# A change to a kernel

A Trainium2 kernel in raw Bass. Each change is traced through the code before it is run; then its result is given, and at the end why.

## The inputs

From the reference program:

~~~python
kernel_name = 'mk_gnn_preln_d4_gnn_r8_bb0fb2'
~~~

The reference program's inputs, by name, type and shape:

~~~text
x: float32 [6250, 128]
src: int32 [100000]
dst: int32 [100000]
edge_attr_128: float32 [100000, 128]
L0_gnn_W: float32 [128, 128]
L0_gnn_att_src: float32 [128]
L0_gnn_att_dst: float32 [128]
L0_gnn_bias: float32 [128]
L1_gnn_Wq: float32 [4, 128, 128]
L1_gnn_Wk: float32 [4, 128, 128]
L1_gnn_gamma: float32 [512]
L1_gnn_beta: float32 [512]
L1_gnn_Wr: float32 [512, 128]
L1_gnn_br: float32 [512]
L1_gnn_Wo: float32 [128, 512]
L1_gnn_bo: float32 [128]
L2_gnn_W_node: float32 [128, 128]
L2_gnn_b_node: float32 [128]
L2_gnn_W_e1: float32 [128, 128]
L2_gnn_b_e1: float32 [128]
L2_gnn_W_e2: float32 [128, 128]
L2_gnn_b_e2: float32 [128]
L2_gnn_W_fc1: float32 [128, 128]
L2_gnn_b_fc1: float32 [128]
L2_gnn_W_fc2: float32 [128, 128]
L2_gnn_b_fc2: float32 [128]
L3_gnn_W1: float32 [128, 256]
L3_gnn_b1: float32 [256]
L3_gnn_W2: float32 [256, 128]
L3_gnn_b2: float32 [128]
~~~

## The kernel

This version passes the check below. Parts that the changes do not touch are left out, as marked.

~~~python
from contextlib import ExitStack
import numpy as np
import concourse.bass as bass
from concourse import mybir
P = 128
C = 8
RING = 4
RING0 = 16
SHARED = 8
RING1 = 10
ROUND, GATHERED = 5, 3
IN_SETUP, IN_TABLES, IN_MAXIMA = 14, 30, 20
# ... lines 13 to 16 left out
HEADS = 4
# ... lines 18 to 39 left out
    def __init__(self, eng, sem, before=0):
        self.eng, self.sem, self.before, self.n = eng, sem, before, 0
# ... lines 42 to 74 left out
    T, NP, N = k.T, k.NP, k.N
    with ExitStack() as ctx:
        sb = lambda n, s, d: ctx.enter_context(nc.sbuf_tensor(n, s, d))
        sem = lambda n: new_semaphore(nc, m, n)
# ... lines 79 to 89 left out
        chain = sem("su_chain")
# ... lines 91 to 93 left out
            def _(sp):
                sp.dma_start(dst_i[:], k.dram["dst_tl"]).then_inc(loaded, 16)
                sp.dma_start(first_i[:], k.dram["dst_first"].partition_broadcast(P)).then_inc(loaded, 16)
                sp.dma_start(last_i[:], k.dram["dst_last"].partition_broadcast(P)).then_inc(loaded, 16)
                sp.dma_start(lo_i[:], k.dram["src_el_t"]).then_inc(loaded, 16)
                sp.dma_start(hi_i[:], k.dram["src_el"]).then_inc(loaded, 16)
                sp.wait_ge(lo_ready, 1)
                sp.dma_start(k.dram["lo_dram"].rearrange("(p t) -> p t", p=P), lo_b[:]).then_inc(stored, 16)
                sp.wait_ge(stored, 16)
                sp.wait_ge(loaded, 80)
            @block.gpsimd
            def _(pool):
                pool.wait_ge(early.idx_loaded, 16)
                gather_straight(pool, k, m, early, k.table[0], 0, IN_SETUP)
# ... lines 108 to 149 left out
    edges = [k.NG * n // 4 for n in range(5)]
# ... lines 151 to 153 left out
def load_x(sp, k, m, x_from, x_loaded):
    for n, (first, last) in enumerate(slabs(k)):
        cols = slice(first * G4, last * G4)
        sp.dma_start(m.x[:, cols, :], x_from.rearrange("(n p) d -> p n d", p=P)[:, cols, :]).then_inc(x_loaded[n], 16)
# ... lines 158 to 168 left out
    NB, NG = k.NB, k.NG
# ... lines 170 to 173 left out
        sb = lambda n, s, d=F32: ctx.enter_context(nc.sbuf_tensor(name + n, s, d))
        sem = lambda n: new_semaphore(nc, m, name + n)
        ps = lambda n: ctx.enter_context(nc.psum_tensor(name + n, [P, 512], F32))
        mv, rstd, shift = sb("mv", [P, NB, 2]), sb("rstd", [P, NB]), sb("shift", [P, NB])
        h = [m.rows[r][:, G4:2 * G4, :] for r in range(4)]
        t_ps = [ps(f"t_ps{b}") for b in range(2)]
        chain, var_ready, std_ready, shift_ready = sem("chain"), sem("var_ready"), sem("std_ready"), sem("shift_ready")
        h_scalar, h_vector, h_raw, t_ready, t_free = sem("h_scalar"), sem("h_vector"), sem("h_raw"), sem("t_ready"), sem("t_free")
        stored = [sem(f"stored{r}") for r in range(4)]
        x_loaded = [sem(f"x_loaded{n}") for n in range(len(slabs(k)))]
# ... lines 184 to 247 left out
                def _(pool):
                    make_constants(pool, m, constants_chain, constants)
# ... lines 250 to 326 left out
    NG, NB = k.NG, k.NB
    with ExitStack() as ctx:
        sb = lambda n, s, d: ctx.enter_context(nc.sbuf_tensor("at_" + n, s, d))
        sem = lambda n: new_semaphore(nc, m, "at_" + n)
        ps = lambda n: ctx.enter_context(nc.psum_tensor("at_" + n, [P, 512], F32))
        wT = sb("wT", [P, P], F32)
        att = sb("att", [P, 2], F32)
        row = sb("row", [1, k.NP], F32)
# ... lines 335 to 339 left out
        copied, moved, chain, turned_ready = sem("copied"), sem("moved"), sem("chain"), sem("turned_ready")
        with nc.Block() as block:
            @block.sync
            def _(sp):
                sp.dma_start(wT[:], k.dram["W0T"]).then_inc(loaded, 16)
                sp.dma_start(att[:, 0:1], k.dram["att_src"].unsqueeze(1)).then_inc(loaded, 16)
                sp.dma_start(att[:, 1:2], k.dram["att_dst"].unsqueeze(1)).then_inc(loaded, 16)
                sp.wait_ge(copied, NG)
                sp.dma_start(k.dram["as_dram"].unsqueeze(0), row[:]).then_inc(moved, 16)
                sp.wait_ge(moved, 16)
                sp.dma_start(a[:], k.dram["as_dram"].rearrange("(b n) -> b n", n=P)).then_inc(moved, 16)
                sp.wait_ge(moved, 32)
            @block.gpsimd
            def _(pool):
                gather_straight(pool, k, m, early, k.table[0], IN_SETUP, IN_TABLES)
# ... lines 355 to 369 left out
            def _(act):
                for g in range(NG):
                    act.wait_ge(spread_ready, g + 1)
                    act.activation(ad[:, g * GN:(g + 1) * GN], d_ps[g % 2][:], ACT.Copy).then_inc(spread, 1)
# ... lines 374 to 391 left out
def lookup_phase(nc, k, m, s_el, early):
    NB, T = k.NB, k.T
# ... lines 394 to 396 left out
        sb = lambda n, s, d: ctx.enter_context(nc.sbuf_tensor("lu_" + n, s, d))
        sem = lambda n: new_semaphore(nc, m, "lu_" + n)
# ... lines 399 to 410 left out
            def _(sp):
                for t, d in ((m.dst_here, "dst_el"), (m.dst_beside[:, 0, :], "dst_before"), (m.dst_beside[:, 1, :], "dst_after")):
                    sp.dma_start(t[:] if d == "dst_el" else t, k.dram[d]).then_inc(early.dst_loaded, 16)
                def load(at):
                    sp.wait_ge(place_free, at.n + 1)
                    sp.dma_start(place[at.r][:], place_rows[:, ds(at.n * (L * P), L * P)]).then_inc(place_ready[at.r], 16)
                skewed(sp, steps, Item, [(0, load)])
            @block.gpsimd
            def _(pool):
                pool.sem_inc(masked_ready, 2)
                for n in range(steps):
                    pool.wait_ge(masked_ready, n + 1)
                    pool.tensor_tensor(away[n % 2][:], m.iota_f[:, 0:NB].unsqueeze(1).to_broadcast([P, L, NB]),
                                       m.src_hi[:, n * L:(n + 1) * L].unsqueeze(2).to_broadcast([P, L, NB]),
                                       ALU.subtract).then_inc(away_ready, 1)
                    gather_straight(pool, k, m, early, k.table[0], IN_SETUP + IN_TABLES + n, 1)
# ... lines 427 to 448 left out
            def _(pe):
                def product(at):
                    pe.wait_ge(onehot_ready, at.n + 1)
                    pe.wait_ge(masked_ready, at.n + 1)
                    for q in range(L):
                        for part in range(3):
                            ins = pe.matmul(block_ps[at.b][:, q, 0:NB], onehot[at.b][:, q * P:(q + 1) * P],
                                            m.as_part[:, part, :], start=(part == 0), stop=(part == 2))
                    ins.then_inc(block_ready, 1)
                skewed(pe, steps, Item, [(0, product)])
def segment_max_phase(nc, k, m, s_el, early):
    T = k.T
    TB, TAIL = T // P, T % P
    with ExitStack() as ctx:
        sb = lambda n, s, d: ctx.enter_context(nc.sbuf_tensor("sg_" + n, s, d))
        sem = lambda n: new_semaphore(nc, m, "sg_" + n)
# ... lines 465 to 474 left out
        t_ps = [[ctx.enter_context(nc.psum_tensor(f"sg_t_ps{n}_{half}", [P, 512], F32)) for half in range(2)] for n in range(3)]
        chain, cols_ready, lines_ready = sem("chain"), sem("cols_ready"), sem("lines_ready")
# ... lines 477 to 496 left out
            def _(pool):
                gather_straight(pool, k, m, early, k.table[0], IN_SETUP + IN_TABLES + T // (2 * C), IN_MAXIMA)
# ... lines 499 to 517 left out
            def _(act):
                for n in range(3):
                    act.wait_ge(turned, 2 * n + 2)
                    act.activation(m.tl[:, n, GN:T], t_ps[n][1][:, 0:T - GN], ACT.Copy).then_inc(taken, 1)
# ... lines 522 to 619 left out
    _, values = nc.values_load_multi_w_load_instructions(
        table[0:1, ds(chunk * C, C)], engines=(eng.engine,), min_val=0, max_val=k.N - 1 if most is None else most,
        skip_runtime_bounds_check_because="setup_phase bounds the bases, and takes this path only where the others fit")
# ... lines 623 to 631 left out
PARTS = 4
# ... lines 633 to 644 left out
    parts = len(landed)
# ... lines 646 to 658 left out
    early = Names()
    early.gathered = [[nc.alloc_semaphore(f"{name}gathered{r}_{q}") for q in range(PARTS)] for r in range(RING1)]
    early.idx_ready = nc.alloc_semaphore(name + "idx_ready")
    early.idx_seen = nc.alloc_semaphore(name + "idx_seen")
    early.all = sum(early.gathered, []) + [early.idx_ready, early.idx_seen]
    return early
def early_rows(nc, name, rows, begun):
    early = Names()
    early.rows, early.begun = rows, begun
    early.gathered = [[nc.alloc_semaphore(f"{name}gathered{r}_{q}") for q in range(2)] for r in range(len(rows))]
    early.idx_loaded, early.dst_loaded = nc.alloc_semaphore(name + "idx_loaded"), nc.alloc_semaphore(name + "dst_loaded")
    early.all = sum(early.gathered, []) + [early.idx_loaded, early.dst_loaded]
# ... lines 671 to 784 left out
def edge_resources(nc, m, ctx, name, onehots=2, early=None, onehot_width=CW):
    sb = lambda n, s, d: ctx.enter_context(nc.sbuf_tensor(name + n, s, d))
    sem = lambda n: new_semaphore(nc, m, name + n)
    s = Names()
    s.early = early
# ... lines 790 to 797 left out
    s.chain = sem("chain")
    return s, sb, sem
def onehot_view(s, wide, b):
    W = CW if wide else W_NARROW
# ... lines 802 to 806 left out
def onehot_of(v, m, s, chunk, w, b):
    W = W_NARROW if w is None else CW
# ... lines 809 to 816 left out
def attention_edges(nc, k, m, acc, ad, early):
    STEPS = C + 7
    with ExitStack() as ctx:
        s, sb, sem = edge_resources(nc, m, ctx, "e0_", early=early, onehot_width=W_NARROW)
# ... lines 821 to 833 left out
        with nc.Block() as block:
            @block.gpsimd
            def _(pool):
                gather_straight(pool, k, m, early, k.table[0], early.begun, len(s.rows) * C)
                both_paths(pool, m, lambda wide: gather_by_window(pool, k, m, s, k.table[0]) if wide
                           else gather_long_ring(pool, k, m, s, k.table[0]))
            @block.scalar
            def _(act):
                def p_of(at):
                    n, chunk, w, b = at.n, at.chunk, at.w, at.b
                    act.wait_ge(diff_ready, n + 1)
                    act.activation(pl[b][:, :, 0], diff[:], ACT.Exp).then_inc(p_ready, 1)
                clear_by_scalar(act, m, acc[:, 1, :]).then_inc(cleared, 1)
                both_paths(act, m, lambda wide: over_chunks(act, k, wide, p_of, RING if wide else len(s.rows)))
            @block.vector
            def _(v):
# ... lines 850 to 854 left out
                def path(wide):
                    W = CW if wide else W_NARROW
# ... lines 857 to 895 left out
            def _(pe):
                def path(wide):
                    W = CW if wide else W_NARROW
# ... lines 899 to 924 left out
    count, rest = rounds_of(k)
# ... lines 926 to 936 left out
def mixed_sum_edges(nc, k, m, name, table):
    NB, NC = k.NB, k.NC
# ... lines 939 to 943 left out
    rounds, rest = rounds_of(k)
# ... lines 945 to 947 left out
        sb = lambda n, s, d: ctx.enter_context(nc.sbuf_tensor(name + n, s, d))
        sem = lambda n: new_semaphore(nc, m, name + n)
        ps = lambda n, s: ctx.enter_context(nc.psum_tensor(name + n, s, F32))
        s = Names()
        acc = m.hT
        s.early, s.onehot_wide = None, None
# ... lines 954 to 984 left out
            def _(sp):
                sp.wait_ge(number_ready, 2)
                sp.dma_start(whole, table.rearrange("(n p) d -> p n d", p=P)).then_inc(whole_loaded, 16)
                sp.wait_ge(whole_loaded, 16)
# ... lines 989 to 1226 left out
def filter_edges(nc, k, m, acc):
    E = C * P
    SETUP = 15
    with ExitStack() as ctx:
        s, sb, sem = edge_resources(nc, m, ctx, "e2_")
# ... lines 1232 to 1255 left out
        with nc.Block() as block:
            @block.sync
            def _(sp):
                for t, d in ((w1, k.dram["We1T"]), (w2, k.dram["We2T"]), (b1, k.dram["b_e1"].unsqueeze(1)),
                             (b2, k.dram["b_e2"].partition_broadcast(3))):
                    sp.dma_start(t[:], d).then_inc(consts, 16)
                def load(at):
                    sp.wait_ge(z1_ready, at.n + 1)
                    sp.dma_start(edge[at.b][:], k.dram["edge_T"][:, ds(at.chunk * E, E)]).then_inc(edge_ready[at.b], 16)
                both_paths(sp, m, lambda wide: over_chunks(sp, k, wide, load))
                sp.wait_ge(consts, 64)
            @block.gpsimd
            def _(pool):
                both_paths(pool, m, lambda wide: gather_program(pool, k, m, s, k.table[2], wide))
            @block.tensor
            def _(pe):
# ... lines 1272 to 1276 left out
                def path(wide):
                    W = CW if wide else W_NARROW
                    def first_product(at):
                        pe.wait_ge(edge_ready[at.b], 16 * (at.pair + 1))
                        pe.wait_ge(z1_free, at.n + 1)
                        for half in range(2):
                            cols = slice(half * 512, (half + 1) * 512)
                            ins = pe.matmul(z1[:, cols], w1[:], edge[at.b][:, cols], start=True, stop=True)
                        ins.then_inc(z1_ready, 1)
                    def second_product(at):
# ... lines 1287 to 1291 left out
                        for t in range(C):
                            cols = slice(t * P, (t + 1) * P)
# ... lines 1294 to 1377 left out
def softmax_edges(nc, k, m, acc, shift_row, top, den, early):
    SHIFTS = 10
    with ExitStack() as ctx:
        s, sb, sem = edge_resources(nc, m, ctx, "e1_", onehots=1, early=early)
        s.rows = m.rows + [m.hT[:, n * C * P:(n + 1) * C * P].rearrange("p (t d) -> p t d", d=P) for n in range(RING1 - RING)]
        s.idx = [sb(f"idx{b}", [P, RING1 * C], I32) for b in range(2)]
        ps = lambda n: ctx.enter_context(nc.psum_tensor("e1_" + n, [P, 512], F32))
# ... lines 1385 to 1397 left out
        t_ps = [ps(f"t{n}") for n in range(2)]
# ... lines 1399 to 1404 left out
        col_ready, col_turned, top_row_ready, top_ready = sem("col_ready"), sem("col_turned"), sem("top_row_ready"), sem("top_ready")
        shifted, p_ready, weights_ready, weights_read = sem("shifted"), sem("p_ready"), sem("weights_ready"), sem("weights_read")
        start, windows, top_row_seen = sem("start"), sem("windows"), sem("top_row_seen")
        def shape(wide):
            W = CW if wide else W_NARROW
# ... lines 1410 to 1419 left out
            def _(sp):
                def load(at):
                    n, chunk, w, b = at.n, at.chunk, at.w, at.b
                    sp.wait_ge(key_free, n + 1)
                    sp.dma_start(key[b][:], k.dram["key_dram"][:, :, ds(chunk_window(sp, k, m, at), CW)]).then_inc(key_ready[b], 16)
                both_paths(sp, m, lambda wide: over_chunks(sp, k, wide, load))
            @block.gpsimd
            def _(pool):
                both_paths(pool, m, lambda wide: gather_windows_of_ring(pool, k, m, s, k.table[1]) if wide
                           else gather_ring(pool, k, m, s, k.table[1], RING))
# ... lines 1430 to 1630 left out
class Node:
    def __init__(self, nc, ctx, k, m, name):
        self.nc, self.ctx, self.k, self.m, self.name = nc, ctx, k, m, name
    def sb(self, n, shape, dt=F32):
        return self.ctx.enter_context(self.nc.sbuf_tensor(self.name + n, shape, dt))
    def ps(self, n):
        return self.ctx.enter_context(self.nc.psum_tensor(self.name + n, [P, 512], F32))
    def sem(self, n):
        return new_semaphore(self.nc, self.m, self.name + n)
# ... lines 1640 to 1643 left out
def attention_output(nc, k, m, acc, ad):
    NB, NG = k.NB, k.NG
    STEPS = 11
    LINES = 4
    with ExitStack() as ctx:
        a = Node(nc, ctx, k, m, "o0_")
        w, bias = a.sb("w", [P, P]), a.sb("bias", [P, P])
        lines, cols = a.sb("lines", [NB, LINES, P]), a.sb("cols", [P, LINES, NB])
        e, top, whole, share = a.sb("e", [P, 2, NB]), a.sb("top", [P, NB]), a.sb("whole", [P, NB]), a.sb("share", [P, 2, NB])
        lines_ps = a.ps("lines_ps")
        y_ps = [[a.ps(f"y{kind}_{b}") for b in range(3)] for kind in range(2)]
        loaded, lines_loaded, lines_ready, chain = a.sem("loaded"), a.sem("lines_loaded"), a.sem("lines_ready"), a.sem("chain")
        shifted, factors, biased = a.sem("shifted"), a.sem("factors"), a.sem("biased")
# ... lines 1657 to 1659 left out
        x_loaded = [a.sem(f"x_loaded{n}") for n in range(len(slabs(k)))]
        with nc.Block() as block:
            @block.sync
            def _(sp):
                for n, row in enumerate((acc[0:1, 1, :], acc[HALF:HALF + 1, 1, :], ad[0:1, :])):
                    sp.dma_start(k.dram["line_dram"][n:n + 1, :], row).then_inc(lines_loaded, 16)
                sp.dma_start(w[:], k.dram["W0"]).then_inc(loaded, 16)
                sp.dma_start(bias[:], k.dram["bias0"].partition_broadcast(P)).then_inc(loaded, 16)
                sp.dma_start(lines[:, 3, :], k.dram["as_dram"].rearrange("(b n) -> b n", n=P)).then_inc(loaded, 16)
                sp.wait_ge(lines_loaded, 48)
                sp.dma_start(lines[:, 0:3, :], k.dram["line_dram"].rearrange("q (b n) -> b q n", n=P)).then_inc(lines_loaded, 16)
                load_x(sp, k, m, k.dram["x_in"], x_loaded)
                sp.wait_ge(loaded, 48)
                sp.wait_ge(lines_loaded, 64)
            @block.gpsimd
            def _(pool):
                pool.wait_ge(loaded, 48)
                add_bias(pool, k, m, bias, x_loaded, biased)
# ... lines 1678 to 1696 left out
            def _(act):
                act.wait_ge(shifted, 1)
                act.activation(e[:], e[:], ACT.Exp).then_inc(factors, 1)
                act.wait_ge(chain, STEPS + 1)
# ... lines 1701 to 1709 left out
            def _(v):
                ch = Chain(v, chain)
                den, most, own_d, own_s = (cols[:, q, :] for q in range(LINES))
# ... lines 1713 to 1722 left out
                v.wait_ge(factors, 1)
# ... lines 1724 to 1727 left out
                v.tensor_tensor(share[:], e[:], whole[:].unsqueeze(1).to_broadcast([P, 2, NB]), ALU.mult).then_inc(chain, 1)
                v.wait_ge(chain, STEPS + 1)
# ... lines 1730 to 1735 left out
                for g in range(NG):
# ... lines 1737 to 1739 left out
                    for b in range(G4):
                        n = g * G4 + b
                        v.scalar_tensor_tensor(m.x[:, n, :], y_ps[0][g % 3][:, b * P:(b + 1) * P], share[:, 0, n:n + 1],
                                               m.x[:, n, :], ALU.mult, ALU.add).then_inc(half_done, 1)
# ... lines 1744 to 1749 left out
def key_phase(nc, k, m, acc, early):
    SCALE = float(P) ** -0.5
    with ExitStack() as ctx:
        a = Node(nc, ctx, k, m, "key_")
        wq, wk, pair = a.sb("wq", [P, HEADS, P]), a.sb("wk", [P, HEADS, P]), a.sb("pair", [P, HEADS, P])
# ... lines 1755 to 1762 left out
        with nc.Block() as block:
            @block.sync
            def _(sp):
                sp.dma_start(wq[:], k.dram["Wq"]).then_inc(loaded, 16)
                sp.dma_start(wk[:], k.dram["Wk"]).then_inc(loaded, 16)
                for g in range(k.NG):
                    sp.wait_ge(taken_low, 2 * (g + 1))
                    sp.wait_ge(taken_high, 2 * (g + 1))
                    sp.dma_start(k.dram["key_dram"][:, :, g * GN:(g + 1) * GN], out[g % OUTS][:]).then_inc(stored[g % OUTS], 16)
                for b in range(OUTS):
                    sp.wait_ge(stored[b], 16 * ((k.NG - b + OUTS - 1) // OUTS))
            @block.gpsimd
            def _(pool):
                first_turn(pool, k, m, early, k.table[1])
            @block.tensor
            def _(pe):
# ... lines 1779 to 1783 left out
                for g in range(k.NG):
                    for h in range(HEADS):
# ... lines 1786 to 1788 left out
                        pe.matmul(key_ps[(g * HEADS + h) % BANKS][:], pair[:, h, :], m.hT[:, g * GN:(g + 1) * GN], start=True, stop=True
                                  ).then_inc(key_ready, 1)
            @block.vector
            def _(v):
                v.wait_ge(pair_ready, 1)
                v.tensor_scalar(pair[:].rearrange("p h d -> p (h d)"), pair_ps[:], SCALE, None, ALU.mult).then_inc(pair_kept, 1)
                for g in range(k.NG):
# ... lines 1796 to 1800 left out
                    v.memset(acc[:, 0:2, g * GN:(g + 1) * GN], 0.0).then_inc(cleared, 1)
                v.wait_ge(cleared, 3 * k.NG)
            @block.scalar
            def _(act):
                for g in range(k.NG):
                    if g >= OUTS:
                        act.wait_ge(stored[g % OUTS], 16 * (g // OUTS))
                    for h in range(2, HEADS):
                        act.wait_ge(key_ready, HEADS * g + h + 1)
# ... lines 1810 to 1861 stand in the diff
        bo, gamma, beta, br = a.sb("bo", [P, P]), a.sb("gamma", [P, HEADS]), a.sb("beta", [P, HEADS]), a.sb("br", [P, HEADS])
        wro = a.sb("wro", [P, P])
# ... lines 1864 to 1873 stand in the diff
        join_chain, stats_chain, scaled, hn_ready, turned, gated = (
            a.sem(n) for n in ("join_chain", "stats_chain", "scaled", "hn_ready", "turned", "gated"))
# ... lines 1876 to 1897 stand in the diff
            def _(pool):
                pool.wait_ge(setup, 3)
# ... lines 1900 to 1905 stand in the diff
                    act.activation(rstd[g % 2][:], mv[:, :, 1], ACT.Sqrt, bias=m.eps[:]).then_inc(std_ready, 1)
                def normalize(g):
                    deviation(g)
                    act.wait_ge(scaled, g + 1)
                    for b in range(G4):
                        act.activation(heads[g % 2][:, b, :], heads[g % 2][:, b, :], ACT.Identity,
                                       bias=shift[g % 2][:, b:b + 1], scale=rstd[g % 2][:, b:b + 1]).then_inc(hn_ready, 1)
                def gate(g):
                    if g >= 1:
                        act.wait_ge(y_ready, g)
                    for h in range(HEADS):
                        act.wait_ge(turned, HEADS * g + h + 1)
                        act.activation(joined[h], t_ps[h % 2][:], ACT.Silu, bias=beta[:, h:h + 1],
                                       scale=gamma[:, h:h + 1]).then_inc(gated, 1)
                normalize(0)
                for g in range(NG):
                    act.preload_act_table_set("silu_and_others")
                    gate(g)
                    if g + 1 < NG:
# ... lines 1925 to 1936 stand in the diff
                            pe.wait_ge(heads_free, G4 * (g - 1) + b + 1)
                        at = slice((g * G4 + b) * P, (g * G4 + b + 1) * P)
                        for h in range(HEADS):
                            ins = pe.matmul(heads_ps[b][:, h * P:(h + 1) * P], acc[:, h, at], wq[:, h, :], start=True, stop=True)
# ... lines 1941 to 1946 stand in the diff
                        for b in range(G4):
                            ins = pe.transpose(t_ps[h % 2][:, b * P:(b + 1) * P], heads[g % 2][:, b, h * P:(h + 1) * P], m.ident[:])
# ... lines 1949 to 1954 stand in the diff
                        at = slice((g * G4 + b) * P, (g * G4 + b + 1) * P)
                        pe.matmul(y_ps[g % 2][:, b * P:(b + 1) * P], m.hT[:, at], wro[:], start=True, stop=False)
                        pe.wait_ge(gated, HEADS * (g + 1))
                        for h in range(HEADS):
# ... lines 1959 to 1966 stand in the diff
                        products(g + 2)
# ... lines 1968 to 1978 stand in the diff
                    for h in range(HEADS):
                        cols = slice(h * P, (h + 1) * P)
                        v.scalar_tensor_tensor(heads[g % 2][:, b, cols], heads_ps[b][:, cols], factor[:, n, h:h + 1],
                                               h_rows[g % 2][:, b, :], ALU.mult, ALU.add).then_inc(join_chain, 1)
                def measure(g, b):
                    n = g * G4 + b
# ... lines 1985 to 1989 left out
                def scale(g, between):
# ... lines 1991 to 1997 left out
                    ch.step(v.reciprocal(rstd[g % 2][:], rstd[g % 2][:]))
# ... lines 1999 to 2006 left out
                def to_x(g):
# ... lines 2008 to 2010 left out
                    v.tensor_tensor(x, x, y_ps[g % 2][:].rearrange("p (b d) -> p b d", b=G4), ALU.add).then_inc(y_taken, 1)
                def group(g, between=None):
                    v.wait_ge(h_rows_loaded[g % 2], 16 * (g // 2 + 1))
                    if g >= 2:
                        v.wait_ge(turned, HEADS * (g - 1))
                    join(g, 0)
                    join(g, 1)
                    measure(g, 0)
                    measure(g, 1)
                    join(g, 2)
                    join(g, 3)
# ... lines 2022 to 2028 stand in the diff
                        group(g + 1, before)
                    elif before is not None:
                        before()
                measure_x(NG - 2)
                to_x(NG - 1)
                measure_x(NG - 1)
                v.wait_ge(measured, G4 * NG)
def filter_output(nc, k, m, acc):
    NG = k.NG
    with ExitStack() as ctx:
        a = Node(nc, ctx, k, m, "o2_")
        w1, w2, b1, bias = a.sb("w1", [P, P]), a.sb("w2", [P, P]), a.sb("b1", [P, 1]), a.sb("bias", [P, P])
        low, top = [a.sb(f"low{b}", [P, GN]) for b in range(2)], [a.sb(f"top{b}", [P, GN]) for b in range(2)]
        mid = [a.sb(f"mid{b}", [P, GN]) for b in range(2)]
        z_ps, y_ps = [a.ps(f"z{b}") for b in range(2)], [a.ps(f"y{b}") for b in range(2)]
        loaded, biased, z_ready, abs_ready, exp_ready, low_ready = (
            a.sem(n) for n in ("loaded", "biased", "z_ready", "abs_ready", "exp_ready", "low_ready"))
        top_ready, mid_ready, y_ready, y_taken, measured = (a.sem(n) for n in ("top_ready", "mid_ready", "y_ready", "y_taken", "measured"))
        x_loaded = [a.sem(f"x_loaded{n}") for n in range(len(slabs(k)))]
        with nc.Block() as block:
            @block.sync
            def _(sp):
                for t, d in ((w1, k.dram["Wf1T"]), (w2, k.dram["Wf2T"]), (b1, k.dram["b_fc1"].unsqueeze(1)), (bias, k.dram["b_fc2"].partition_broadcast(P))):
                    sp.dma_start(t[:], d).then_inc(loaded, 16)
                load_x(sp, k, m, k.dram["x_dram"], x_loaded)
                sp.wait_ge(loaded, 64)
            @block.gpsimd
            def _(pool):
                pool.wait_ge(loaded, 64)
                add_bias(pool, k, m, bias, x_loaded, biased)
            @block.tensor
            def _(pe):
                pe.wait_ge(loaded, 64)
                def first(g):
                    if g >= 2:
                        pe.wait_ge(abs_ready, g - 1)
                        pe.wait_ge(top_ready, g - 1)
                    pe.matmul(z_ps[g % 2][:], w1[:], acc[:, g * GN:(g + 1) * GN], start=True, stop=True).then_inc(z_ready, 1)
# ... lines 2067 to 2080 left out
            def _(act):
                act.preload_act_table_set("natural_log_exp_and_others")
                act.wait_ge(loaded, 64)
                for g in range(NG):
# ... lines 2085 to 2088 left out
                    act.activation(t[:], z_ps[g % 2][:], ACT.Abs, bias=b1[:]).then_inc(abs_ready, 1)
                    act.activation(top[g % 2][:], z_ps[g % 2][:], ACT.Relu, bias=b1[:]).then_inc(top_ready, 1)
                    act.wait_ge(abs_ready, g + 1)
                    act.activation(t[:], t[:], ACT.Exp, scale=-1.0).then_inc(exp_ready, 1)
                    act.wait_ge(exp_ready, g + 1)
                    act.activation(t[:], t[:], ACT.Ln, bias=1.0).then_inc(low_ready, 1)
            @block.vector
            def _(v):
                v.wait_ge(loaded, 64)
                def middle(g):
                    v.wait_ge(low_ready, g + 1)
                    v.wait_ge(top_ready, g + 1)
                    if g >= 2:
                        v.wait_ge(y_ready, g - 1)
                    v.scalar_tensor_tensor(mid[g % 2][:], low[g % 2][:], -LOG2, top[g % 2][:], ALU.add, ALU.add).then_inc(mid_ready, 1)
# ... lines 2104 to 2106 left out
                def to_x(g):
# ... lines 2108 to 2110 left out
                    v.tensor_tensor(x, x, y_ps[g % 2][:].rearrange("p (b d) -> p b d", b=G4), ALU.add).then_inc(y_taken, 1)
# ... lines 2112 to 2121 left out
def perceptron_output(nc, k, m, x_to):
    with ExitStack() as ctx:
        a = Node(nc, ctx, k, m, "o3_")
        w1, w2, b1, bias = a.sb("w1", [P, 2 * P]), a.sb("w2", [P, 2, P]), a.sb("b1", [P, 2]), a.sb("bias", [P, P])
        mid = [a.sb(f"mid{b}", [P, 2, GN]) for b in range(2)]
        z_ps, y_ps = [[a.ps(f"z{b}_{half}") for half in range(2)] for b in range(2)], [a.ps(f"y{b}") for b in range(2)]
        loaded, z_ready, mid_ready, chain, y_ready, y_free = (
            a.sem(n) for n in ("loaded", "z_ready", "mid_ready", "chain", "y_ready", "y_free"))
        kept = a.sem("kept")
        with nc.Block() as block:
            @block.sync
            def _(sp):
                for t, d in ((w1, k.dram["W1"]), (w2, k.dram["W2"]), (b1, k.dram["b1"]), (bias, k.dram["b2"].partition_broadcast(P))):
                    sp.dma_start(t[:], d).then_inc(loaded, 16)
                sp.wait_ge(loaded, 64)
                def keep(at):
                    sp.wait_ge(y_free, at.n + 3)
                    sp.dma_start(x_to.rearrange("(n p) d -> p n d", p=P)[:, ds(at.n * G4, G4), :],
                                 m.x[:, ds(at.n * G4, G4), :]).then_inc(kept, 16)
                skewed(sp, k.NG, Item, [(0, keep)])
                sp.wait_ge(kept, 16 * k.NG)
            @block.tensor
            def _(pe):
# ... lines 2145 to 2151 left out
                def second(at):
                    pe.wait_ge(y_free, at.n + 1)
                    pe.wait_ge(mid_ready, 2 * at.n + 6)
                    for q in range(G4):
                        cols = slice(q * P, (q + 1) * P)
# ... lines 2157 to 2162 left out
            def _(act):
                act.wait_ge(loaded, 64)
                act.sem_inc(y_ready, 2)
                def relu(at):
                    act.wait_ge(y_ready, at.n + 1)
                    for half in range(2):
                        act.wait_ge(z_ready, 2 * at.n + half + 1)
                        act.activation(mid[at.b][:, half, :], z_ps[at.b][half][:], ACT.Relu, bias=b1[:, half:half + 1]
                                       ).then_inc(mid_ready, 1)
                skewed(act, k.NG, Item, [(0, relu)])
            @block.vector
            def _(v):
                v.wait_ge(loaded, 64)
                v.sem_inc(y_free, 2)
                def to_x(at):
                    ch = Chain(v, chain, at.n * 2)
                    v.wait_ge(y_ready, at.n + 3)
                    add_to_x(v, m, at.n, y_ps[at.b], bias, ch)
                    ch.close(2)
                    v.sem_inc(y_free, 1)
                skewed(v, k.NG, Item, [(-1, to_x)])
def build(nc, k):
    k.NC, k.NB, k.NG, k.NW = k.T // C, k.NP // P, k.NP // GN, k.NP // CW
    m = Names()
    m.semaphores = []
    def sbuf(ctx, name, shape, dt=F32):
        return ctx.enter_context(nc.sbuf_tensor("m_" + name, shape, dt))
    def nodes(ctx, layer):
        m.x = sbuf(ctx, f"x_{layer}", [P, k.NB, P])
    with ExitStack() as whole:
# ... lines 2193 to 2200 left out
        m.ident = sbuf(whole, "ident", [P, P])
        m.ones = sbuf(whole, "ones", [P, P])
# ... lines 2203 to 2206 left out
        m.hT = sbuf(whole, "hT", [P, k.NP])
        m.stats = m.rows[2][:, 0:G4, :].rearrange("p t d -> p (t d)")[:, 0:6 * k.NB].rearrange("p (n c) -> p n c", c=6)
        with ExitStack() as layer:
# ... lines 2210 to 2216 left out
            with ExitStack() as first:
# ... lines 2218 to 2221 left out
                m.src_hi, m.as_part = sbuf(first, "src_hi", [P, k.T]), sbuf(first, "as_part", [P, 3, k.NB], BF16)
                with ExitStack() as su:
                    m.base_f = sbuf(su, "base_f", [P, k.T])
                    setup_phase(nc, k, m, early)
                attention_tables_phase(nc, k, m, ad, early)
                s_el = sbuf(first, "s_el", [P, k.T])
                m.dst_here, m.dst_beside = sbuf(first, "dst_here", [P, k.T], I32), sbuf(first, "dst_beside", [P, 2, k.T], I32)
# ... lines 2229 to 2232 left out
            acc = sbuf(layer, "acc0", [P, 2, k.NP])
            attention_edges(nc, k, m, acc, ad, early)
            m.x = m.more[:, 0:k.NB * P].rearrange("p (n d) -> p n d", d=P)
            attention_output(nc, k, m, acc, ad)
            norm_phase(nc, k, m, "n1_", k.table[1], x_to=k.dram["x_dram"], hT_to=k.dram["hT_dram"])
        early = early_semaphores(nc, "g1_")
        with ExitStack() as layer:
            acc = sbuf(layer, "acc1", [P, HEADS, k.NP])
            key_phase(nc, k, m, acc, early)
# ... lines 2242 to 2256 stand in the diff
        nodes(whole, 3)
        with ExitStack() as layer:
            acc = sbuf(layer, "acc2", [P, k.NP])
            filter_edges(nc, k, m, acc)
            filter_output(nc, k, m, acc)
            norm_phase(nc, k, m, "n3_", k.table[3])
# ... lines 2263 to 2266 left out
def kernel(**inputs):
# ... lines 2268 to 2270 left out
    N, E = a["x"].shape[0], a["src"].shape[0]
    NP, T = padded(N, E)
    EP = T * P
    x = np.zeros((NP, P), np.float32)
# ... lines 2275 to 2305 left out
    k.N, k.NP, k.T = N, NP, T
    k.dram = {name: nc.dram_tensor(name, value.shape, mybir.dt.from_np(value.dtype), kind="ExternalInput").ap()
              for name, value in arrays.items()}
# ... lines 2309 to 2312 left out
        k.dram[name] = nc.dram_tensor(name, shape, dt).ap()
# ... lines 2314 to 2317 left out
~~~

## The check

Each version is built for the chip and then run in the instruction-level simulator with its race detector on. The run must end, and the outputs must be finite and agree with the reference within bounds. A version can fail by a data race, a semaphore race, a deadlock, NaN or inf, wrong values, a read of memory that it has not written, or a refusal by the build. The simulator fills memory that was never written with NaN and refuses most reads of bytes that still belong to an earlier tile. The race detector takes semaphore waits and drains, with what follows from them, as order. Queue order serves between TensorE's matmuls and transposes, except in the row-tile case below; on another engine it does not order a compute instruction's write after an earlier compute instruction's read, whatever the distance. It also counts as data races, when nothing orders them, two engines on one PSUM bank and 32-partition quadrant, reads included; two matmuls from different row tiles of one tiling mode into one bank and quadrant; and two Pool instructions in which different Q7 cores both read or both write the same 16 partitions, the cores being counted from each operand's start partition. A wait on an engine's compute instruction covers its earlier compute instructions. Most reads of SBUF or PSUM bytes last written under another tensor's name are refused, padding included.

## Change 1, to the kernel above

~~~diff
--- before.py
+++ after.py
@@ -1810,52 +1810,12 @@
                         act.activation(out[g % OUTS][:, h, :], key_ps[(g * HEADS + h) % BANKS][:], ACT.Copy).then_inc(taken_high, 1)
                     for h in range(2, HEADS):
                         clear_by_scalar(act, m, acc[:, h, g * GN:(g + 1) * GN]).then_inc(cleared, 1)
-def factor_phase(nc, k, m, shift_row, top, den, factor):
-    PARTS = 4
-    with ExitStack() as ctx:
-        a = Node(nc, ctx, k, m, "fa_")
-        negative, inverse = a.sb("negative", [HEADS, 1]), a.sb("inverse", [P, HEADS])
-        f_ps, den_ps = a.ps("f_ps"), a.ps("den_ps")
-        den_ready, top_ready, row_ready, cols_ready, factor_ready, chain = (
-            a.sem(n) for n in ("den_ready", "top_ready", "row_ready", "cols_ready", "factor_ready", "chain"))
-        edges = [k.NB * n // PARTS for n in range(PARTS + 1)]
-        hT_loaded = a.sem("hT_loaded")
-        with nc.Block() as block:
-            @block.sync
-            def _(sp):
-                for n in range(PARTS):
-                    cols = slice(edges[n] * P, edges[n + 1] * P)
-                    sp.dma_start(m.hT[:, cols], k.dram["hT_dram"][:, cols]).then_inc(hT_loaded, 16)
-                sp.wait_ge(hT_loaded, 16 * PARTS)
-            @block.tensor
-            def _(pe):
-                pe.matmul(den_ps[:, 0:HEADS], m.ones[:], den[:], start=True, stop=True).then_inc(den_ready, 1)
-                for n in range(PARTS):
-                    pe.wait_ge(row_ready, n + 1)
-                    for b in range(edges[n], edges[n + 1]):
-                        ins = pe.matmul(f_ps[:, b * HEADS:(b + 1) * HEADS], shift_row[:, b * P:(b + 1) * P],
-                                        m.ident[0:HEADS, 0:HEADS], start=True, stop=True)
-                ins.then_inc(cols_ready, 1)
-            @block.scalar
-            def _(act):
-                act.wait_ge(top_ready, 1)
-                for n in range(PARTS):
-                    row = shift_row[:, edges[n] * P:edges[n + 1] * P]
-                    act.activation(row, row, ACT.Exp, bias=negative[:]).then_inc(row_ready, 1)
-            @block.vector
-            def _(v):
-                v.tensor_scalar(negative[:], top[:], -1.0, None, ALU.mult).then_inc(top_ready, 1)
-                v.wait_ge(den_ready, 1)
-                v.reciprocal(inverse[:], den_ps[:, 0:HEADS]).then_inc(chain, 1)
-                v.wait_ge(chain, 1)
-                v.wait_ge(cols_ready, 1)
-                v.tensor_tensor(factor[:], f_ps[:, 0:k.NB * HEADS].rearrange("p (b h) -> p b h", h=HEADS),
-                                inverse[:].unsqueeze(1).to_broadcast([P, k.NB, HEADS]), ALU.mult).then_inc(factor_ready, 1)
-                v.wait_ge(factor_ready, 1)
-def softmax_output(nc, k, m, acc, factor):
+def softmax_output(nc, k, m, acc, shift_row, top, den, factor):
     F = HEADS * P
     NG = k.NG
     STATS = 9
+    PARTS = 4
+    edges = [k.NB * n // PARTS for n in range(PARTS + 1)]
     with ExitStack() as ctx:
         a = Node(nc, ctx, k, m, "o1_")
         wr, br_rep, wq, wo = (m.rows[2 + n // 2][:, n % 2 * HEADS:(n % 2 + 1) * HEADS, :] for n in range(4))
@@ -1864,10 +1824,15 @@
         heads = [a.sb(f"heads{b}", [P, G4, F]) for b in range(2)]
         joined = [m.rows[h // 2][:].rearrange("p t d -> p (t d)")[:, h % 2 * GN:(h % 2 + 1) * GN] for h in range(HEADS)]
         h_rows = [a.sb("h_rows", [P, G4, P])[:], br_rep]
+        negative, inverse = a.sb("negative", [HEADS, 1]), a.sb("inverse", [P, HEADS])
         stats, mv = a.sb("stats", [P, G4, 6]), a.sb("mv", [P, G4, 2])
         rstd, shift = [a.sb(f"rstd{b}", [P, G4]) for b in range(2)], [a.sb(f"shift{b}", [P, G4]) for b in range(2)]
         heads_ps = [a.ps(f"heads_ps{b}") for b in range(G4)]
         t_ps, y_ps = [a.ps(f"t_ps{b}") for b in range(2)], [a.ps(f"y_ps{b}") for b in range(2)]
+        den_ps, f_of = t_ps[0][:, 0:HEADS], lambda n: (t_ps[1] if n else y_ps[1])[:, 0:k.NB * HEADS]
+        den_ready, top_ready, row_ready, cols_ready, factor_ready, inverse_ready = (
+            a.sem(n) for n in ("den_ready", "top_ready", "row_ready", "cols_ready", "factor_ready", "inverse_ready"))
+        wq_loaded, hT_loaded = a.sem("wq_loaded"), a.sem("hT_loaded")
         loaded, setup, setup_ps = a.sem("loaded"), a.sem("setup"), a.sem("setup_ps")
         heads_ready, heads_free, h_rows_free = (a.sem(n) for n in ("heads_ready", "heads_free", "h_rows_free"))
         h_rows_loaded = [a.sem(f"h_rows_loaded{b}") for b in range(2)]
@@ -1876,22 +1841,30 @@
         y_ready, y_taken, biased = a.sem("y_ready"), a.sem("y_taken"), a.sem("biased")
         var_ready, std_ready, measured = a.sem("var_ready"), a.sem("std_ready"), a.sem("measured")
         x_loaded = [a.sem(f"x_loaded{n}") for n in range(len(slabs(k)))]
-        parts = ((wq, k.dram["WqT"]), (wr, k.dram["Wr"]), (wo, k.dram["WoT"]), (br[:], k.dram["br"]),
+        parts = ((wr, k.dram["Wr"]), (wo, k.dram["WoT"]), (br[:], k.dram["br"]),
                  (bo[:], k.dram["bo"].partition_broadcast(P)), (gamma[:], k.dram["gamma"]), (beta[:], k.dram["beta"]))
         with nc.Block() as block:
             @block.sync
             def _(sp):
+                sp.dma_start(wq, k.dram["WqT"]).then_inc(wq_loaded, 16)
                 for t, d in parts:
                     sp.dma_start(t, d).then_inc(loaded, 16)
-                load_x(sp, k, m, k.dram["x_dram"], x_loaded)
                 for g in range(NG):
                     if g == 1:
+                        for n in range(PARTS):
+                            cols = slice(edges[n] * P, edges[n + 1] * P)
+                            sp.dma_start(m.hT[:, cols], k.dram["hT_dram"][:, cols]).then_inc(hT_loaded, 16)
                         sp.wait_ge(setup_ps, 1)
+                    if g == 2:
+                        sp.wait_ge(cols_ready, PARTS)
+                        load_x(sp, k, m, k.dram["x_dram"], x_loaded)
                     if g >= 2:
                         sp.wait_ge(h_rows_free, g - 1)
                     sp.dma_start(h_rows[g % 2], k.table[1].rearrange("(n p) d -> p n d", p=P)[:, g * G4:(g + 1) * G4, :]
                                  ).then_inc(h_rows_loaded[g % 2], 16)
                 sp.wait_ge(loaded, 16 * len(parts))
+                sp.wait_ge(wq_loaded, 16)
+                sp.wait_ge(hT_loaded, 16 * PARTS)
                 for b in range(2):
                     sp.wait_ge(h_rows_loaded[b], 16 * ((NG + 1 - b) // 2))
             @block.gpsimd
@@ -1900,6 +1873,10 @@
                 add_bias(pool, k, m, bo, x_loaded, biased)
             @block.scalar
             def _(act):
+                act.wait_ge(top_ready, 1)
+                for n in range(PARTS):
+                    row = shift_row[:, edges[n] * P:edges[n + 1] * P]
+                    act.activation(row, row, ACT.Exp, bias=negative[:]).then_inc(row_ready, 1)
                 act.wait_ge(loaded, 16 * len(parts))
                 def deviation(g):
                     act.wait_ge(var_ready, g + 1)
@@ -1925,12 +1902,19 @@
                         normalize(g + 1)
             @block.tensor
             def _(pe):
-                pe.wait_ge(setup, 1)
-                for h in range(HEADS):
-                    pe.matmul(y_ps[0][:, 0:P], wr[:, h, :], wo[:, h, :], start=(h == 0), stop=(h == HEADS - 1))
-                for h in range(HEADS):
-                    ins = pe.matmul(y_ps[0][:, P:2 * P], br_rep[:, h, :], wo[:, h, :], start=(h == 0), stop=(h == HEADS - 1))
-                ins.then_inc(setup_ps, 1)
+                def set_up():
+                    pe.wait_ge(setup, 1)
+                    for h in range(HEADS):
+                        pe.matmul(y_ps[0][:, 0:P], wr[:, h, :], wo[:, h, :], start=(h == 0), stop=(h == HEADS - 1))
+                    for h in range(HEADS):
+                        ins = pe.matmul(y_ps[0][:, P:2 * P], br_rep[:, h, :], wo[:, h, :], start=(h == 0), stop=(h == HEADS - 1))
+                    ins.then_inc(setup_ps, 1)
+                def columns(n):
+                    pe.wait_ge(row_ready, n + 1)
+                    for b in range(edges[n], edges[n + 1]):
+                        ins = pe.matmul(f_of(n)[:, b * HEADS:(b + 1) * HEADS], shift_row[:, b * P:(b + 1) * P],
+                                        m.ident[0:HEADS, 0:HEADS], start=True, stop=True)
+                    ins.then_inc(cols_ready, 1)
                 def products(g):
                     for b in range(G4):
                         if g >= 1:
@@ -1941,6 +1925,9 @@
                         ins.then_inc(heads_ready, 1)
                 def turn_heads(g):
                     pe.wait_ge(hn_ready, G4 * (g + 1))
+                    if g == 0:
+                        pe.wait_ge(inverse_ready, 1)
+                        pe.wait_ge(factor_ready, PARTS)
                     for h in range(HEADS):
                         if HEADS * g + h >= 2:
                             pe.wait_ge(gated, HEADS * g + h - 1)
@@ -1949,6 +1936,10 @@
                         ins.then_inc(turned, 1)
                 def output(g):
                     pe.wait_ge(setup, 3)
+                    if g == 0:
+                        pe.wait_ge(hT_loaded, 16 * PARTS)
+                    if g == 1:
+                        pe.wait_ge(factor_ready, 1)
                     if g >= 2:
                         pe.wait_ge(y_taken, g - 1)
                     for b in range(G4):
@@ -1959,8 +1950,15 @@
                             ins = pe.matmul(y_ps[g % 2][:, b * P:(b + 1) * P], joined[h][:, b * P:(b + 1) * P], wo[:, h, :],
                                             start=False, stop=(h == HEADS - 1))
                     ins.then_inc(y_ready, 1)
+                pe.matmul(den_ps, m.ones[:], den[:], start=True, stop=True).then_inc(den_ready, 1)
+                columns(0)
+                pe.wait_ge(wq_loaded, 16)
                 products(0)
+                set_up()
+                columns(1)
                 products(1)
+                columns(2)
+                columns(3)
                 for g in range(NG):
                     turn_heads(g)
                     if g + 2 < NG:
@@ -1968,11 +1966,19 @@
                     output(g)
             @block.vector
             def _(v):
+                v.tensor_scalar(negative[:], top[:], -1.0, None, ALU.mult).then_inc(top_ready, 1)
+                v.wait_ge(den_ready, 1)
+                v.reciprocal(inverse[:], den_ps).then_inc(inverse_ready, 1)
+                v.wait_ge(inverse_ready, 1)
                 v.wait_ge(loaded, 16 * len(parts))
                 v.tensor_copy(br_rep, over(br[:], [P, HEADS, P])).then_inc(setup, 1)
-                v.wait_ge(setup_ps, 1)
-                v.tensor_copy(wro[:], y_ps[0][:, 0:P]).then_inc(setup, 1)
-                v.tensor_tensor(bo[:], bo[:], y_ps[0][:, P:2 * P], ALU.add).then_inc(setup, 1)
+                def factors(n):
+                    v.wait_ge(cols_ready, PARTS if n else 1)
+                    blocks = slice(edges[n], edges[n + 1])
+                    v.tensor_tensor(factor[:, blocks, :], f_of(n).rearrange("p (b h) -> p b h", h=HEADS)[:, blocks, :],
+                                    inverse[:].unsqueeze(1).to_broadcast([P, edges[n + 1] - edges[n], HEADS]), ALU.mult).then_inc(factor_ready, 1)
+                    v.wait_ge(factor_ready, n + 1)
+                factors(0)
                 def join(g, b):
                     n = g * G4 + b
                     v.wait_ge(heads_ready, n + 1)
@@ -2022,7 +2028,13 @@
                     measure(g, 2)
                     measure(g, 3)
                     scale(g, between)
-                group(0)
+                def rest():
+                    for n in range(1, PARTS):
+                        factors(n)
+                group(0, rest)
+                v.wait_ge(setup_ps, 1)
+                v.tensor_copy(wro[:], y_ps[0][:, 0:P]).then_inc(setup, 1)
+                v.tensor_tensor(bo[:], bo[:], y_ps[0][:, P:2 * P], ALU.add).then_inc(setup, 1)
                 for g in range(NG):
                     before = (lambda: to_x(g - 1)) if g >= 1 else None
                     if g + 1 < NG:
@@ -2242,15 +2254,13 @@
             clear_semaphores(nc, m)
             m.semaphores += early.all
             factor = sbuf(layer, "factor", [P, k.NB, HEADS])
-            with ExitStack() as ctx:
-                top = sbuf(ctx, "top", [HEADS, 1])
-                den = sbuf(ctx, "den", [P, HEADS])
-                shift_row = sbuf(ctx, "shift_row", [HEADS, k.NP])
-                softmax_edges(nc, k, m, acc, shift_row, top, den, early)
-                factor_phase(nc, k, m, shift_row, top, den, factor)
+            top = sbuf(layer, "top", [HEADS, 1])
+            den = sbuf(layer, "den", [P, HEADS])
             with ExitStack() as ctx:
                 nodes(ctx, 2)
-                softmax_output(nc, k, m, acc, factor)
+                shift_row = m.x[0:HEADS].rearrange("p n d -> p (n d)")
+                softmax_edges(nc, k, m, acc, shift_row, top, den, early)
+                softmax_output(nc, k, m, acc, shift_row, top, den, factor)
                 norm_phase(nc, k, m, "n2_", x_to=k.dram["x_dram"],
                            product=(k.dram["WnT"], k.dram["b_node"], k.table[2]))
         clear_semaphores(nc, m)
~~~

### Trace

1. Inventory, in diff order.
 - `factor_phase` is deleted: its block, 2 PSUM tensors, 7 semaphores and hT reload.
 - `softmax_output` gains `shift_row, top, den`, `PARTS`, `edges`.
 - SBUF `negative` and `inverse` are added. `den_ps` aliases t_ps[0], `f_of(0)` y_ps[1], `f_of(1..3)` t_ps[1]. Eight semaphores are added.
 - SP: wq goes on its own semaphore, `parts` has 6 entries, hT loads move to g == 1, `load_x` to g == 2.
 - Scalar: four Exps go in front.
 - PE: `set_up` and `columns` become functions, with new waits in `turn_heads` and `output`.
 - Vector: `negative`, `inverse`, `factors(0)`; `rest` is passed to group 0; the wro/bo setup moves after group 0.
 - build: `top` and `den` live in `layer`; `shift_row` is a view of m.x partitions 0 to 3.

2. Sizes. `softmax_edges` slices six rows of 1024 columns from `m.hT`, so NP >= 6144 and NB >= 48. `m.stats` fits 6*NB in 512, so NB <= 85. For NB = 48: edges 0, 12, 24, 36, 48 and NG = 12. NB*HEADS <= 340 fits a 512-column bank.

3. Does group 0 read factors not yet made? `join(0, b)` reads `factor[:, n, ...]` for n = 0..3. `factors(0)` writes blocks 0 to at least 11 and ends with `v.wait_ge(factor_ready, 1)`. Group 1 needs blocks 4 to 7, already there; group 3 needs 12 to 15, which come from `rest`, run inside group 0. That `scale` calls `between` is in left-out lines, but later groups already pass `before` through it. Covered.

4. PSUM banks: 4 heads_ps + 2 t_ps + 2 y_ps = 8, the full set, with no new allocation.
 - t_ps[0]: the den matmul writes, Vector reads after `den_ready`, and PE next writes it in `turn_heads(0)`, after `pe.wait_ge(inverse_ready, 1)`.
 - y_ps[1]: `columns(0)` writes; `factors(0)` reads after cols_ready 1. `columns(1..3)` go to t_ps[1], so PE does not touch the bank being read. The next writer is `output(1)`, behind `pe.wait_ge(factor_ready, 1)`.
 - t_ps[1]: `factors(1..3)` each wait `PARTS`, so all column matmuls have finished. The next writer, `turn_heads(0)` with h = 1, is behind `pe.wait_ge(factor_ready, PARTS)`.
 - y_ps[0]: `set_up` writes, Vector reads after setup_ps, and `output(0)` waits setup 3.
 No two engines meet on a bank.

5. Accumulate bits. The Trainium skill's PSUM page says a first matmul clears bits over the whole bank, not data. Each column matmul is a one-shot start and stop on its own four columns, so clearing its neighbours' bits loses nothing. The two groups of `set_up` run one after the other. The column matmuls all start at partition 0, one row tile.

6. shift_row in m.x. `m.x[0:HEADS]` flattened is [4, NP]. Softmax_edges fills it under m.x's name, the name read later. Exp waits `top_ready`; PE waits `row_ready >= n + 1`. When does `load_x` overwrite it? At g == 2, after `sp.wait_ge(cols_ready, PARTS)`. The fourth increment rides on the last matmul of `columns(3)`, and a wait on it covers the earlier PE reads; the Exps precede those through `row_ready`. Pool's `add_bias` and the x users follow `x_loaded`. The overwrite is ordered.

7. hT. The edge phase's ring slices of hT end with that block. Four DMAs add 16 each; PE waits 64 before its first read in `output(0)`. The full 64 needs every transfer complete, so one shared semaphore is enough.

8. wq. `products(0)` used to be behind setup 1; now `pe.wait_ge(wq_loaded, 16)` stands before it. wr, wo and br_rep are read in `set_up`, behind setup 1, which Vector raises after `loaded` 96. The SP overwrite of br_rep as h_rows[1] at g == 1 waits setup_ps, raised by the last set_up matmul.

9. Deadlock by hand.
 - Vector: negative (top_ready 1), then den_ready, inverse, loaded, setup 1, cols_ready 1, factors(0), then group 0.
 - Scalar: four Exps, row_ready 4, then `loaded`.
 - PE: den, columns(0), products(0), set_up (setup 1 exists), columns(1), products(1).
 `products(1)` waits heads_free 1..4. Does that come before `rest`, which waits cols_ready 4? The increments are in lines left out. Their per-block count, `G4 * (g - 1) + b + 1`, points to join or measure, which in group 0 all run before `scale(g, between)`. Joins need heads_ready from `products(0)` and h_rows_loaded[0], issued at g = 0 with no wait. So PE reaches columns(2) and columns(3), and `rest` completes.

10. Continuing. SP at g = 1 waits setup_ps, reached without group 1. At g = 2 it waits cols_ready 4, which needs only group 0's heads_free. PE's `turn_heads(0)` needs hn_ready 4, from Scalar after `scale(0)`, and factor_ready 4. Vector then passes setup_ps and raises setup to 3, which `output(0)` and Pool need. `to_x(0)` first runs at g = 1, after x is requested; no earlier SP wait depends on it. The middle and last trips keep the old waits. No cycle shows.

11. Vector's own reads. `inverse` is waited by `inverse_ready`; each factor write by `factor_ready >= n + 1`; br_rep's readers by setup 1. `top` and `den` come from softmax_edges' finished block. The small operands are legal: Vector takes one PSUM tensor plus one SBUF tensor in `factors`.

12. Space. During the edge phase m.x costs NP*4 bytes per partition, the same as the old [HEADS, NP] row, since an allocation reserves its bytes on all partitions. `top`, `den`, `negative` and `inverse` add well under 1 KiB. Semaphores go from 7 to 8. `shift_row` as a view rather than a tensor is sliced the same way in the printed lines.

13. Weighing. The riskiest access is `load_x` overwriting the bytes of shift_row; `sp.wait_ge(cols_ready, PARTS)` closes it. The shared banks t_ps[1] and y_ps[1] are closed by the factor_ready waits. What remains is where heads_free is raised and the position of `between`, both unseen. The forecast is a pass.

Verdict before the run: it passes the check (chance of passing: 85 in 100).

### Result

The version passed the check. It also gave the right result on a Trainium2 chip.

## Why change 1 passed

A near version failed with a data race:

~~~text
PsumBankConflict: PSUM bank conflict (core 0): PE WRITE(o1_y_ps1) and the earlier DVE READ(o1_y_ps1) both use PSUM bank 7, partitions 0-31, and nothing orders them: the earlier instruction is DVE instruction #4253 and engine PE is only synchronized with DVE instructions through #4252.
Prior Instruction I-18688 : DVE Reciprocal wait:S[o1_den_ready]>=1 out=[dt.float32@o1_inverse_set:[[4, 128], [1, 4]]] in=[dt.float32@o1_y_ps1_set+256:[[512, 128], [1, 4]]]  update:S[o1_inverse_ready]++1
[cut]
~~~

From that version to this one (the hunks that bear on the fault; one other is left out):

~~~diff
--- before.py
+++ after.py
@@ -1830,5 +1830,5 @@
         heads_ps = [a.ps(f"heads_ps{b}") for b in range(G4)]
         t_ps, y_ps = [a.ps(f"t_ps{b}") for b in range(2)], [a.ps(f"y_ps{b}") for b in range(2)]
-        f_ps, den_ps = y_ps[1][:, 0:k.NB * HEADS], y_ps[1][:, 2 * P:2 * P + HEADS]
+        den_ps, f_of = t_ps[0][:, 0:HEADS], lambda n: (t_ps[1] if n else y_ps[1])[:, 0:k.NB * HEADS]
         den_ready, top_ready, row_ready, cols_ready, factor_ready, inverse_ready = (
             a.sem(n) for n in ("den_ready", "top_ready", "row_ready", "cols_ready", "factor_ready", "inverse_ready"))
@@ -1913,5 +1913,5 @@
                     pe.wait_ge(row_ready, n + 1)
                     for b in range(edges[n], edges[n + 1]):
-                        ins = pe.matmul(f_ps[:, b * HEADS:(b + 1) * HEADS], shift_row[:, b * P:(b + 1) * P],
+                        ins = pe.matmul(f_of(n)[:, b * HEADS:(b + 1) * HEADS], shift_row[:, b * P:(b + 1) * P],
                                         m.ident[0:HEADS, 0:HEADS], start=True, stop=True)
                     ins.then_inc(cols_ready, 1)
@@ -1926,4 +1926,7 @@
                 def turn_heads(g):
                     pe.wait_ge(hn_ready, G4 * (g + 1))
+                    if g == 0:
+                        pe.wait_ge(inverse_ready, 1)
+                        pe.wait_ge(factor_ready, PARTS)
                     for h in range(HEADS):
                         if HEADS * g + h >= 2:
@@ -1937,5 +1940,5 @@
                         pe.wait_ge(hT_loaded, 16 * PARTS)
                     if g == 1:
-                        pe.wait_ge(factor_ready, PARTS)
+                        pe.wait_ge(factor_ready, 1)
                     if g >= 2:
                         pe.wait_ge(y_taken, g - 1)
@@ -1971,7 +1974,7 @@
                 v.tensor_copy(br_rep, over(br[:], [P, HEADS, P])).then_inc(setup, 1)
                 def factors(n):
-                    v.wait_ge(cols_ready, n + 1)
+                    v.wait_ge(cols_ready, PARTS if n else 1)
                     blocks = slice(edges[n], edges[n + 1])
-                    v.tensor_tensor(factor[:, blocks, :], f_ps.rearrange("p (b h) -> p b h", h=HEADS)[:, blocks, :],
+                    v.tensor_tensor(factor[:, blocks, :], f_of(n).rearrange("p (b h) -> p b h", h=HEADS)[:, blocks, :],
                                     inverse[:].unsqueeze(1).to_broadcast([P, edges[n + 1] - edges[n], HEADS]), ALU.mult).then_inc(factor_ready, 1)
                     v.wait_ge(factor_ready, n + 1)
~~~

The easiest break was in the few PSUM banks that the factor work borrows. In the near version `den_ps` and `f_ps` were both slices of `y_ps[1]`. The message shows Vector's `Reciprocal` reading `o1_y_ps1_set+256`, the `2 * P` slice, while a PE write to the same bank is ordered only after DVE #4252. That write is likely the first matmul of `columns(0)`: it waits only `row_ready`, which follows Vector's `top_ready` increment, the instruction just before the reciprocal. The columns differ, but the check's rule counts two engines on one bank and quadrant as a race, reads included. The Trainium skill's PSUM page says such a collision also raises an error on the chip.

Here `den_ps` is `t_ps[0]`, `columns(0)` writes `y_ps[1]` and the later columns write `t_ps[1]`. So PE writes none of these three banks while Vector reads it: `factors` waits `PARTS if n else 1`, `turn_heads(0)` waits `inverse_ready` 1 and `factor_ready` `PARTS`, and `output(1)` waits `factor_ready` 1. With one shared bank, `columns(1)` could also have met the read of `factors(0)`. The message does not show that pair (not run as a separate case).

The trace in hindsight. Step 4 decided it: it paired each borrowed bank's Vector reader with the next PE writer and the wait between them, including the read of `den_ps`, now on `t_ps[0]`, which raced on `y_ps[1]` in the near version. The closing step ranked `load_x` over `shift_row` as riskiest; that order is sound, though the near run points at the banks. Steps 3 and 9 rested on left-out lines for where `scale` calls `between` and where `heads_free` is raised, and step 6 on the unseen fill of `shift_row`. The pass settles these for the checked run: it ended, with no unwritten read and no race.

To carry over. When small results are moved into PSUM banks that other work also uses, list for each bank every other engine's read and the next PE write, and find the wait between them. Disjoint columns of one bank and quadrant do not separate two engines.
